# A change to a kernel

A Trainium2 kernel in raw Bass. Each change is traced through the code before it is run; then its result is given, and at the end why.

## The inputs

The reference program's inputs, by name, type and shape:

~~~text
x: float32 [1, 2048, 256]
ctx_1024: float32 [1, 1601, 256]
L0_attn_w_qkv: float32 [768, 256]
L0_attn_w_out: float32 [256, 256]
L0_attn_b_out: float32 [256]
L0_xattn_w_cq: float32 [256]
L0_xattn_b_cq: float32 []
L0_xattn_w_c: float32 [256]
L0_xattn_b_c: float32 []
L0_xattn_w_q: float32 [256]
L0_xattn_b_q: float32 []
L0_xattn_W_l: float32 [256, 1024]
L0_xattn_b_l: float32 [256]
L0_ffn_Wm: float32 [256, 256]
L0_ffn_bm: float32 [256]
L0_ffn_expert_emb: float32 [32, 16]
L0_ffn_W1: float32 [16, 32, 128]
L0_ffn_b1: float32 [16, 128]
L0_ffn_W2: float32 [16, 128, 32]
L0_ffn_b2: float32 [16, 32]
L0_ffn_Wo: float32 [256, 256]
L0_ffn_bo: float32 [256]
~~~

## The kernel

This version passes the check below. Parts that the changes do not touch are left out, as marked.

~~~python
from contextlib import ExitStack
import concourse.bass as bass
from concourse import mybir
F32 = mybir.dt.float32
F32R = mybir.dt.float32r
BF16 = mybir.dt.bfloat16
ALU = mybir.AluOpType
ACT = mybir.ActivationFunctionType
AX = mybir.AxisListType
P = 128
T = 2048
D = 256
KD = D // P
NB = T // P
CH = 512
NC = T // CH
BPC = CH // P
LN_EPS = 1e-5
NH, HD = 16, 16
HG = 4
# ... lines 21 to 25 left out
KROWS = HD * len(Q_PART)
MROWS = KROWS + 3
L = 1601
LB = (L + P - 1) // P
LLAST = L - (LB - 1) * P
LPAD = L + L % 2
FH, FD = 8, 32
NE, EI = 16, 128
EG = 4
NEG = NE // EG
# ... lines 36 to 39 left out
def at(i, n=1):
    return bass.ds(i, n)
# ... lines 42 to 48 left out
    def __init__(self, eng, sem, base=0):
        self.eng, self.sem, self.base, self.n = eng, sem, base, 0
# ... lines 51 to 58 left out
class Phase:
# ... lines 60 to 66 left out
    def sb(self, name, shape, dt=F32):
        return self.stack.enter_context(self.nc.sbuf_tensor(f"{self.name}_{name}", shape, dt))
    def ps(self, name, shape, dt=F32):
        return self.stack.enter_context(self.nc.psum_tensor(f"{self.name}_{name}", shape, dt))
    def sem(self, name):
# ... lines 72 to 100 left out
class Turn:
    def __init__(self, ph, name, banks, ident):
        self.banks, self.ident = banks, ident
        self.turned, self.high_done, self.low_done = (
            ph.sem(f"{name}_{n}") for n in ("turned", "high_done", "low_done"))
    def turn(self, pe, src, c, k, ready=None):
# ... lines 107 to 111 left out
        for j in range(BPC):
            last = pe.transpose(self.banks[n % 2][:, j * P:(j + 1) * P], src[:, c * BPC + j, k * P:(k + 1) * P],
                                self.ident[:, :])
        last.then_inc(self.turned, 1)
    def high(self, act, hi, c, k, plain=None):
# ... lines 117 to 121 left out
    def low(self, dve, hi, lo, c, k):
        n = c * KD + k
        dve.wait_ge(self.high_done, n + 1)
        dve.tensor_tensor(lo, self.banks[n % 2], hi, ALU.subtract).then_inc(self.low_done, 1)
def phase_qkv(nc, io, keep):
    with Phase(nc, "qkv") as ph:
# ... lines 128 to 134 left out
        banks = ph.ps("banks", [P, 8, CH])
        ln = LayerNorm(ph, "ln")
        turn = Turn(ph, "turn", (banks[:, 0, :], banks[:, 1, :]), ident)
        w_in, wh_done, w_split, qk_ready, p1_ready, r1_ready, p2_ready, p3_ready, v_ready, v_out, v_out_act = map(ph.sem, (
            "w_in", "wh_done", "w_split", "qk_ready", "p1_ready", "r1_ready", "p2_ready", "p3_ready", "v_ready", "v_out", "v_out_act"))
        x_in = [ph.sem(f"x_in{c}") for c in range(NC)]
        stored = [ph.sem(f"stored{n}") for n in range(3)]
# ... lines 142 to 146 left out
        def _(sp):
# ... lines 148 to 150 left out
            for n in range(NQ):
                ft, c = n % FT, n // FT
                sp.wait_ge(p3_ready, n + 1)
                sp.dma_start(io["qk_parts"][ft // KD, :, at((ft % KD) * P, P), tokens(c)].rearrange("a p t -> p a t"),
                             parts[:, n % 3, :, :]).then_inc(stored[n % 3], 16)
            for s in range(3):
                sp.wait_ge(stored[s], 16 * len(range(s, NQ, 3)))
        @block.gpsimd
        def _(pool):
# ... lines 160 to 164 left out
            pool.tensor_tensor(wl[:, :, :], w[:, :, :], wh[:, :, :], ALU.subtract).then_inc(w_split, 1)
        @block.vector
        def _(dve):
# ... lines 168 to 179 left out
            def low(c):
# ... lines 181 to 199 left out
        def _(act):
            def first(n):
                act.wait_ge(qk_ready, n + 1)
                if n >= 3:
                    act.wait_ge(stored[n % 3], 16 * (n // 3))
                act.activation(parts[:, n % 3, 0, :], banks[:, QB + n % 3, :], ACT.Copy).then_inc(p1_ready, 1)
            def second(n):
                act.wait_ge(r1_ready, n + 1)
                act.activation(parts[:, n % 3, 1, :], rem[:, n % 3, :], ACT.Copy).then_inc(p2_ready, 1)
            def high(c):
# ... lines 210 to 257 left out
def phase_attention(nc, io, keep):
    with Phase(nc, "att") as ph:
# ... lines 260 to 268 left out
        NTURN = 3 * HG * NB // 2
# ... lines 270 to 273 left out
        banks = ph.ps("banks", [P, 8, CH])
        S, M, O, R = 0, 4, 6, 7
        rowbank = banks[0:NTURN, R, :].bitcast(BF16)
        const_in, stack_in, ones_ready, pmax_ready, vg_zero, m_ready, m_done, chain_s, nm_split, nmT_ready, \
            nmT_copied, nm_in, vg_ready, s_ready, exp_done, pv_done, o_copied, o_turned, o_scaled, rden_ready, constb_in = map(ph.sem, (
# ... lines 279 to 289 left out
        def _(sp):
# ... lines 291 to 300 left out
            for g in range(NG):
                sp.wait_ge(nmT_copied, g + 1)
                for part in range(3):
                    for turn, a, b in NROW[part]:
                        first = (turn * NTURN + a - part * HG * NB) * P
# ... lines 306 to 308 left out
        def _(pool):
            for dst, name in ((identb, "ident"), (mask_qk, "mask_qk"), (mask_kq, "mask_kq")):
                pool.dma_start(dst[:, :], io[name]).then_inc(constb_in, 16)
            pool.memset(kst[KROWS:MROWS, :], 1.0).then_inc(ones_ready, 1)
        @block.tensor
        def _(pe):
            def max_tile(r, u):
# ... lines 316 to 322 left out
                last = pe.matmul(out, qst[0:KROWS, at(r * (HG * T) + h * T + qb * P, P)],
                                 kst[0:KROWS, at(r * (HG * T) + h * T + c * CH, width)], start=True, stop=not diagonal)
                if diagonal:
                    last = pe.matmul(out[:, width - P:width], identb[:, :], mask_qk[:, :], start=False, stop=True)
                last.then_inc(m_ready, 1)
            def turn_maxima(r):
                pe.wait_ge(nm_split, r + 1)
                columns = npart[:, :, :].rearrange("p a n -> p (a n)")
                for half in range(2):
                    last = pe.transpose(rowbank[:, half * P:(half + 1) * P], columns[:, half * NTURN:(half + 1) * NTURN],
                                        identb[:, :])
                last.then_inc(nmT_ready, 1)
            def scores(g, s, pair):
                qc, kb, off = steps[s]
                if s >= 1:
                    pe.wait_ge(exp_done, g * (2 * NS) + 2 * (s - 1) + pair + 1)
                for h in (2 * pair, 2 * pair + 1):
                    out = banks[:, S + h, off:CH]
                    diagonal = kb >= BPC * qc
                    last = pe.matmul(out, kst[0:MROWS, at(g * (HG * T) + h * T + kb * P, P)],
                                     qst[0:MROWS, at(g * (HG * T) + h * T + qc * CH + off, CH - off)],
                                     start=True, stop=not diagonal)
                    if diagonal:
                        last = pe.matmul(out[:, 0:P], identb[:, :], mask_kq[:, :], start=False, stop=True)
                last.then_inc(s_ready, 1)
            def values(g, s):
# ... lines 349 to 354 left out
                for h in range(HG):
                    last = pe.matmul(banks[32 * h:32 * h + 32, O, off:CH], vg[:, kb, h, :], prob[:, s % 3, h, off:CH],
                                     start=kb == 0, stop=kb == BPC * qc + BPC - 1)
                last.then_inc(pv_done, 1)
            def turn_output(g, qc, both):
# ... lines 360 to 363 left out
                for j in range(BPC):
                    last = pe.transpose(banks[:, R, j * P:(j + 1) * P], osb[:, qc % 2, j * P:(j + 1) * P], ident[:, :])
                last.then_inc(o_turned, 1)
# ... lines 367 to 404 left out
        def _(act):
            def round_(loop):
                for s in range(NS):
# ... lines 408 to 410 left out
                    for pair in range(2):
                        act.wait_ge(s_ready, g * (2 * NS) + 2 * s + pair + 1)
# ... lines 413 to 427 left out
        def _(dve):
# ... lines 429 to 433 left out
            def split_maxima(r):
# ... lines 435 to 441 left out
                dve.tensor_tensor(npart[:, 2, :], nrem[:, :], npart[:, 1, :], ALU.subtract).then_inc(nm_split, 1)
# ... lines 443 to 449 left out
            def scale_output(g, qc):
# ... lines 451 to 454 left out
                dve.tensor_tensor(keep["attn"][:, qc * BPC:(qc + 1) * BPC, at(g * (HG * HD), HG * HD)]
                                  .rearrange("p b (h d) -> p b h d", h=HG), turned[:, :, :, 0:HD],
                                  rden[:, :, :].unsqueeze(3).broadcast_to([P, BPC, HG, HD]), ALU.mult).then_inc(o_scaled, 1)
# ... lines 458 to 487 left out
def phase_projection(nc, io, keep):
    x1, cn, cT, ch, cl = (keep[n] for n in ("x1", "cn", "cT", "ch", "cl"))
    with Phase(nc, "proj") as ph:
# ... lines 491 to 493 left out
        banks = ph.ps("banks", [P, 8, CH])
# ... lines 495 to 497 left out
        w_in, x_in, wh_done, w_split, xb_done, o_ready, o_added = map(ph.sem, (
# ... lines 499 to 507 left out
        def _(pool):
            pool.wait_ge(x_in, 32)
            for b in range(NB):
                pool.tensor_tensor(x1[:, b, :], x1[:, b, :], bias[:, :], ALU.add).then_inc(xb_done, 1)
        @block.vector
        def _(dve):
# ... lines 514 to 516 left out
            dve.tensor_tensor(wl[:, :, :], w[:, :, :], wh[:, :, :], ALU.subtract).then_inc(w_split, 1)
# ... lines 518 to 525 left out
            for c in range(NC):
                for b in range(c * BPC, (c + 1) * BPC):
                    dve.wait_ge(o_ready, b + 1)
                    dve.wait_ge(xb_done, b + 1)
                    dve.tensor_tensor(x1[:, b, :], banks[:, 4 + b % 2, 0:D], x1[:, b, :], ALU.add).then_inc(o_added, 1)
# ... lines 531 to 582 left out
def phase_cross(nc, io, keep):
    cT = keep["cT"]
    with Phase(nc, "cross") as ph:
# ... lines 586 to 592 left out
        banks = ph.ps("banks", [P, 8, CH])
        S, R, O = 0, 4, 6
        GROUPS = [list(range(t, min(t + 4, LB))) for t in range(0, LB, 4)]
        NGR = len(GROUPS)
        rows = lambda t: P if t < LB - 1 else LLAST
        in_, q_in, split_s, split_done, cw_s, cw_ready, s_ready, nm_ready, exp_done, turned, high_done, low_done, \
            o_ready, r_ready, o_done, qT_split = map(ph.sem, (
# ... lines 600 to 611 left out
        def _(pool):
# ... lines 613 to 616 left out
            pool.tensor_tensor(ql[:, 0:LB - 1, :], q[:, 0:LB - 1, :], qh[:, 0:LB - 1, :], ALU.subtract).then_inc(split_done, 1)
            pool.tensor_tensor(ql[0:LLAST, LB - 1, :], q[0:LLAST, LB - 1, :], qh[0:LLAST, LB - 1, :],
                               ALU.subtract).then_inc(split_done, 1)
        @block.vector
        def _(dve):
            def weigh(i, first=False):
                for k in range(KD):
                    dve.tensor_scalar(cw[:, k, :], cT[:, k, at(i * P, P)], wcol[:, 0, k:k + 1], wcol[:, 1, k:k + 1],
                                      ALU.mult, ALU.add).then_inc(cw_s, 1)
                dve.wait_ge(cw_s, i * 3 + 2)
                dve.tensor_copy(cwh[:, :, :], cw[:, :, :]).then_inc(cw_s, 1)
                dve.wait_ge(cw_s, i * 3 + 3)
                dve.tensor_tensor(cwl[:, :, :], cw[:, :, :], cwh[:, :, :], ALU.subtract).then_inc(cw_ready, 1)
# ... lines 630 to 633 left out
            def low(i):
                for g, ts in enumerate(GROUPS):
                    dve.wait_ge(high_done, i * NGR + g + 1)
                    r = rows(ts[-1])
                    dve.tensor_tensor(pTl[0:r, ts[0]:ts[-1] + 1, :], banks[0:r, R + g % 2, 0:len(ts) * P]
                                      .rearrange("p (t c) -> p t c", c=P), pTh[0:r, ts[0]:ts[-1] + 1, :],
                                      ALU.subtract).then_inc(low_done, 1)
            def normalise(i):
                dve.reciprocal(rtotal[:, at(i)], total[:, at(i)]).then_inc(r_ready, 1)
                dve.wait_ge(r_ready, i + 1)
                dve.wait_ge(o_ready, i + 1)
                dve.tensor_scalar(keep["c2q"][:, at(i), :].rearrange("p a d -> p (a d)"), banks[:, O, 0:D],
                                  rtotal[:, at(i)], None, ALU.mult).then_inc(o_done, 1)
# ... lines 647 to 651 left out
            dve.tensor_tensor(qTl[:, :, :], qT[:, :, :], qTh[:, :, :], ALU.subtract).then_inc(qT_split, 1)
# ... lines 653 to 665 left out
        def _(act):
            def exponent(i):
                act.wait_ge(nm_ready, i + 1)
                act.activation(prob[:, :], banks[:, S:S + 4, :].rearrange("p b c -> p (b c)")[:, 0:L], ACT.Exp,
                               bias=keep["nmax"][:, at(i)], accum_out=total[:, at(i)]).then_inc(exp_done, 1)
            def high(i):
# ... lines 672 to 682 left out
        def _(pe):
            CHUNKS = [(a, min(a + CH, LPAD)) for a in range(0, LPAD, CH)]
            def score(i, chunk, first=False):
# ... lines 686 to 690 left out
                last = split_product(pe, banks[:, S + chunk, 0:b - a],
                                     [(cwh[:, k, :], cwl[:, k, :], qTh[:, k, a:b], qTl[:, k, a:b]) for k in range(KD)])
                if chunk == len(CHUNKS) - 1:
                    last.then_inc(s_ready, 1)
            def turn(i, g, first=False):
# ... lines 696 to 699 left out
                for n, t in enumerate(GROUPS[g]):
                    last = pe.transpose(banks[0:rows(t), R + g % 2, n * P:(n + 1) * P], prob[:, t * P:t * P + rows(t)],
                                        ident[:, :])
                last.then_inc(turned, 1)
            def attend(i):
                pe.wait_ge(low_done, (i + 1) * NGR)
                pe.wait_ge(o_done, FREE + i)
                split_product(pe, banks[:, O, 0:D], [(pTh[0:rows(t), t, :], pTl[0:rows(t), t, :], qh[0:rows(t), t, :],
                                                      ql[0:rows(t), t, :]) for t in range(LB)]).then_inc(o_ready, 1)
# ... lines 709 to 726 left out
def phase_fuse(nc, io, keep):
    x1, cn, cT, ch, cl, c2q = (keep[n] for n in ("x1", "cn", "cT", "ch", "cl", "c2q"))
    with Phase(nc, "fuse") as ph:
# ... lines 730 to 740 left out
        banks = ph.ps("banks", [P, 8, CH])
# ... lines 742 to 744 left out
        in_, chain_s, w_split, xb_done, mul_done, mh_done, ml_done, z_ready, z_added, sm, sm_e, sm_pe, w_fused = map(ph.sem, (
            "in", "dve_chain", "w_split", "xb_done", "mul_done", "mh_done", "ml_done", "z_ready", "z_added", "sm",
            "sm_e", "sm_pe", "w_fused"))
        SM = 6
# ... lines 749 to 759 left out
        def _(pool):
            pool.wait_ge(in_, 128)
            for b in range(NB):
                pool.tensor_tensor(x1[:, b, :], x1[:, b, :], bias[:, :], ALU.add).then_inc(xb_done, 1)
        @block.vector
        def _(dve):
# ... lines 766 to 773 left out
            chain.link(dve.tensor_tensor(smax[:, :], rowc[:, :], keep["nmax"][:, :], ALU.subtract))
            for n in range(3):
                chain.link(dve.tensor_scalar(smax[:, :], smax[:, :], bs[:, n:n + 1], None, ALU.add))
            dve.tensor_reduce(one[:, 0:1], smax[:, :], AX.X, ALU.max).then_inc(sm, 1)
            low_parts = slice(KD, 3 * KD)
            chain.link(dve.tensor_copy(wh[:, low_parts, :], w[:, low_parts, :]))
            dve.tensor_tensor(wl[:, low_parts, :], w[:, low_parts, :], wh[:, low_parts, :], ALU.subtract).then_inc(w_split, 1)
# ... lines 781 to 787 left out
            dve.tensor_scalar(q2c[0:1, :], banks[0:1, SM + 1, 0:D], one[0:1, 4:5], None, ALU.mult).then_inc(sm, 1)
            dve.wait_ge(sm_pe, 5)
            chain.link(dve.tensor_copy(q2col[:, :], banks[:, SM, 256:256 + KD]))
            for k in range(KD):
                chain.then(dve.scalar_tensor_tensor(out=w[:, k, :], in0=w[:, 3 * KD + k, :], scalar=q2col[:, k:k + 1],
                                                    in1=w[:, k, :], op0=ALU.mult, op1=ALU.add))
            chain.wait()
            chain.link(dve.tensor_copy(wh[:, 0:KD, :], w[:, 0:KD, :]))
            dve.tensor_tensor(wl[:, 0:KD, :], w[:, 0:KD, :], wh[:, 0:KD, :], ALU.subtract).then_inc(w_fused, 1)
            def low_q(c):
                for k in range(KD):
# ... lines 799 to 802 left out
                    dve.tensor_tensor(mul[:, k, :], turn_q.banks[n % 2], cT[:, k, tokens(c)], ALU.mult).then_inc(mul_done, 1)
                    turn_q.low(dve, qTh[:, c % 2, k, :], qTl[:, c % 2, k, :], c, k)
                for k in range(KD):
                    dve.wait_ge(mh_done, c * KD + k + 1)
                    dve.tensor_tensor(ml[:, c % 2, k, :], mul[:, k, :], mh[:, c % 2, k, :], ALU.subtract).then_inc(ml_done, 1)
            def low_n(c):
                for k in range(KD):
                    turn_n.low(dve, keep["nh"][:, k, tokens(c)], keep["nl"][:, k, tokens(c)], c, k)
            low_q(0)
            for c in range(NC):
                if c + 1 < NC:
                    low_q(c + 1)
                for b in range(c * BPC, (c + 1) * BPC):
                    dve.wait_ge(z_ready, b + 1)
                    dve.wait_ge(xb_done, b + 1)
                    dve.tensor_tensor(x1[:, b, :], banks[:, 4 + b % 2, 0:D], x1[:, b, :], ALU.add).then_inc(z_added, 1)
# ... lines 819 to 825 left out
        def _(act):
            act.wait_ge(sm, 3)
            act.activation(e[:, :], smax[:, :], ACT.Exp, bias=one[:, 2:3], accum_out=one[:, 3:4]).then_inc(sm_e, 1)
            def high_q(c):
                for k in range(KD):
                    if c >= 2:
                        act.wait_ge(z_ready, (c - 1) * BPC)
                    turn_q.high(act, qTh[:, c % 2, k, :], c, k)
# ... lines 834 to 836 left out
            def high_n(c):
                for k in range(KD):
                    turn_n.high(act, keep["nh"][:, k, tokens(c)], c, k)
# ... lines 840 to 848 left out
        def _(pe):
# ... lines 850 to 856 left out
            for b in range(NB):
                last = pe.matmul(banks[0:1, SM + 1, 0:D], e[:, b:b + 1], cn[:, b, :], start=b == 0, stop=b == NB - 1)
            last.then_inc(sm_pe, 1)
            pe.wait_ge(sm, 4)
            for k in range(KD):
                last = pe.matmul(banks[:, SM, 256 + k:257 + k], q2c[0:1, k * P:(k + 1) * P], ones[0:1, 0:1],
                                 start=True, stop=True)
            last.then_inc(sm_pe, 1)
# ... lines 865 to 870 left out
            def fuse(c):
# ... lines 872 to 876 left out
                for b in range(c * BPC, (c + 1) * BPC):
                    if b >= 2:
                        pe.wait_ge(z_added, b - 1)
                    tok, own = slice(b * P, (b + 1) * P), slice((b % BPC) * P, (b % BPC + 1) * P)
                    terms = [(ch[:, k, tok], cl[:, k, tok], wh[:, k, :], wl[:, k, :]) for k in range(KD)]
                    terms += [(qTh[:, c % 2, k, own], qTl[:, c % 2, k, own], wh[:, KD + k, :], wl[:, KD + k, :])
                              for k in range(KD)]
                    terms += [(mh[:, c % 2, k, own], ml[:, c % 2, k, own], wh[:, 2 * KD + k, :], wl[:, 2 * KD + k, :])
# ... lines 885 to 894 left out
def phase_route(nc, io, keep):
    nh, nl, stack, wT = (keep[n] for n in ("nh", "nl", "stack", "wT"))
    with Phase(nc, "route") as ph:
        ident, identb = ph.sb("ident", [P, P]), ph.sb("identb", [P, P], BF16)
        w, wh, wl = ph.sb("w", [P, KD, D]), ph.sb("wh", [P, KD, D], F32R), ph.sb("wl", [P, KD, D], F32R)
        HE = FH * NE
        gw, gh, gl = ph.sb("gw", [P, HE // 2]), ph.sb("gh", [P, HE // 2], F32R), ph.sb("gl", [P, HE // 2], F32R)
        bcol, iota = ph.sb("bcol", [P, KD]), ph.sb("iota", [P, NE])
        th, tl = ph.sb("th", [P, 2, CH], F32R), ph.sb("tl", [P, 2, CH], F32R)
        G = BPC * FH
        row = {n: ph.sb(n, [P, G, NE]) for n in ("shifted", "expd", "prob", "eq", "cand", "first", "rest", "second", "wgt", "rem")}
        col = {n: ph.sb(n, [P, G]) for n in ("max", "sum", "rsum", "top", "pick")}
        parts = ph.sb("parts", [P, BPC, FH // 2, 3, 2 * NE], BF16)
        banks = ph.ps("banks", [P, 8, CH])
        X, GB, TB = 0, 2, 4
        in_, chain_s, w_split, h_ready, th_done, tl_done, stacked0, stacked1, g_ready, shifted, expd, w1_done, rem_done, \
            w2_done, w3_done, turned, copied, identb_in = map(ph.sem, (
                "in", "dve_chain", "w_split", "h_ready", "th_done", "tl_done", "stacked0", "stacked1", "g_ready", "shifted",
                "expd", "w1_done", "rem_done", "w2_done", "w3_done", "turned", "copied", "identb_in"))
# ... lines 914 to 916 left out
        def _(sp):
            for dst, name in ((ident, "ident"), (gw, "gate"), (bcol, "bm"), (iota, "iota")):
                sp.dma_start(dst[:, :], io[name]).then_inc(in_, 16)
            sp.dma_start(w[:, :, :], io["wm"].rearrange("(k p) f -> p k f", p=P)).then_inc(in_, 16)
            for n in range(KD * NC):
# ... lines 922 to 924 left out
                for rows, src in enumerate((th, tl, th)):
                    for h in range(4):
                        sp.dma_start(stack[rows * FD:(rows + 1) * FD, n, h, :].bitcast(F32),
# ... lines 928 to 935 left out
        def _(dve):
# ... lines 937 to 940 left out
            dve.tensor_tensor(wl[:, :, :], w[:, :, :], wh[:, :, :], ALU.subtract).then_inc(w_split, 1)
            dve.tensor_tensor(gl[:, :], gw[:, :], gh[:, :], ALU.subtract).then_inc(w_split, 1)
            def spread(a):
                return a[:, :].unsqueeze(2).broadcast_to([P, G, NE])
            def pick(probs, out):
                chain.link(dve.tensor_reduce(col["top"][:, :], probs[:, :, :], AX.X, ALU.max))
                chain.link(dve.tensor_tensor(row["eq"][:, :, :], probs[:, :, :], spread(col["top"]), ALU.is_equal))
                chain.link(dve.tensor_tensor(row["cand"][:, :, :], row["eq"][:, :, :],
                                             iota[:, :].unsqueeze(1).broadcast_to([P, G, NE]), ALU.mult))
                chain.link(dve.tensor_reduce(col["pick"][:, :], row["cand"][:, :, :], AX.X, ALU.max))
                chain.link(dve.tensor_tensor(out[:, :, :], row["cand"][:, :, :], spread(col["pick"]), ALU.is_equal))
            def pair(n):
                dve.wait_ge(th_done, n + 1)
                dve.scalar_tensor_tensor(out=tl[:, n % 2, :], in0=banks[:, X + n % 2, :], scalar=bcol[:, n % KD:n % KD + 1],
                                         in1=th[:, n % 2, :], op0=ALU.add, op1=ALU.subtract).then_inc(tl_done, 1)
            for c in range(NC):
                for k in range(KD):
                    pair(c * KD + k)
# ... lines 959 to 961 left out
                dve.tensor_tensor(row["shifted"][:, :, :], gates, spread(col["max"]), ALU.subtract).then_inc(shifted, 1)
                dve.wait_ge(expd, c + 1)
                chain.link(dve.tensor_reduce(col["sum"][:, :], row["expd"][:, :, :], AX.X, ALU.add))
                chain.link(dve.reciprocal(col["rsum"][:, :], col["sum"][:, :]))
                chain.link(dve.tensor_tensor(row["prob"][:, :, :], row["expd"][:, :, :], spread(col["rsum"]), ALU.mult))
                pick(row["prob"], row["first"])
                chain.link(dve.scalar_tensor_tensor(out=row["rest"][:, :, :], in0=row["first"][:, :, :], scalar=-2.0,
                                                    in1=row["prob"][:, :, :], op0=ALU.mult, op1=ALU.add))
                pick(row["rest"], row["second"])
                chain.link(dve.tensor_tensor(row["first"][:, :, :], row["first"][:, :, :], row["second"][:, :, :], ALU.add))
                if c >= 1:
                    dve.wait_ge(rem_done, c)
                dve.tensor_tensor(row["wgt"][:, :, :], row["first"][:, :, :], row["prob"][:, :, :], ALU.mult).then_inc(w1_done, 1)
                dve.wait_ge(w2_done, 2 * c + 1)
                wide = lambda n: row[n][:, :, :].rearrange("p (b q h) e -> p b q (h e)", b=BPC, q=FH // 2)
                dve.tensor_tensor(wide("rem"), wide("wgt"), parts[:, :, :, 0, :], ALU.subtract).then_inc(rem_done, 1)
                dve.wait_ge(w2_done, 2 * c + 2)
                dve.tensor_tensor(parts[:, :, :, 2, :], wide("rem"), parts[:, :, :, 1, :], ALU.subtract).then_inc(w3_done, 1)
        @block.scalar
        def _(act):
            act.wait_ge(in_, 80)
            for c in range(NC):
# ... lines 984 to 992 left out
                wide = lambda n: row[n][:, :, :].rearrange("p (b q h) e -> p b q (h e)", b=BPC, q=FH // 2)
# ... lines 994 to 996 left out
                act.activation(parts[:, :, :, 0, :], wide("wgt"), ACT.Copy).then_inc(w2_done, 1)
                act.wait_ge(rem_done, c + 1)
                act.activation(parts[:, :, :, 1, :], wide("rem"), ACT.Copy).then_inc(w2_done, 1)
                act.wait_ge(turned, c + 1)
                for q in range(FH // 2):
                    src = banks[0:96, TB + q // 2, :].bitcast(BF16)[:, (q % 2) * CH:(q % 2 + 1) * CH]
                    act.activation(wT[:, c * 2 + q // 2, q % 2, :], src, ACT.Copy).then_inc(copied, 1)
        @block.tensor
        def _(pe):
# ... lines 1006 to 1008 left out
            def product(c):
                for k in range(KD):
# ... lines 1011 to 1013 left out
                    feat = slice(k * P, (k + 1) * P)
                    split_product(pe, banks[:, X + n % 2, :], [(wh[:, j, feat], wl[:, j, feat], nh[:, j, tokens(c)],
                                                                nl[:, j, tokens(c)]) for j in range(KD)]).then_inc(h_ready, 1)
            def gate(c):
                pe.wait_ge(tl_done, (c + 1) * KD)
                for b in range(BPC):
                    for k in range(KD):
                        tok, at_ = slice(b * P, (b + 1) * P), b * P + k * (HE // 2)
                        last = split_product(pe, banks[:, GB + c % 2, at_:at_ + HE // 2],
                                             [(th[:, k, tok], tl[:, k, tok], gh[:, :], gl[:, :])])
                last.then_inc(g_ready, 1)
            def turn(c):
                pe.wait_ge(w3_done, c + 1)
                if c >= 1:
                    pe.wait_ge(copied, c * (FH // 2))
                for q in range(FH // 2):
                    dst = banks[0:96, TB + q // 2, :].bitcast(BF16)
                    for b in range(BPC):
                        last = pe.transpose(dst[:, (q % 2) * CH + b * P:(q % 2) * CH + (b + 1) * P],
                                            parts[:, b, q, :, :].rearrange("p a e -> p (a e)"), identb[:, :])
                last.then_inc(turned, 1)
            product(0)
            for c in range(NC):
                gate(c)
                if c + 1 < NC:
                    product(c + 1)
                turn(c)
def phase_experts(nc, io, keep):
    nh, nl, stack, wT, x2 = (keep[n] for n in ("nh", "nl", "stack", "wT", "x1"))
    acc = keep["v"][:, 0:8, :].rearrange("p (q h c) d -> p q h (c d)", q=2, h=2)
    prod = keep["v"][:, 8:16, :].rearrange("p (q h c) d -> p q h (c d)", q=2, h=2)
    hid0 = keep["attn"][:, :, :].rearrange("p (e h c) d -> p e h (c d)", e=EG, h=2)
    high, low = (a[:, :, :].rearrange("p k t -> p (k t)") for a in (nh, nl))
    R = KD * NC
    NST = 2 * NEG
    NX = NST * EG
    with Phase(nc, "ffn") as ph:
        w1 = ph.sb("w1", [96, NE, EI], F32R)
        w2 = ph.sb("w2", [P, NE, FD])
        b1, b2 = ph.sb("b1", [P, NE]), ph.sb("b2", [P, NEG])
        spread_w = ph.sb("spread_w", [96, 2 * NEG, P], BF16)
        sum_w = ph.sb("sum_w", [P, FD])
        wo, woh, wol = ph.sb("wo", [P, KD, D]), ph.sb("woh", [P, KD, D], F32R), ph.sb("wol", [P, KD, D], F32R)
        bias = ph.sb("bias", [P, D])
        hid1 = ph.sb("hid1", [P, EG, 2, CH])
        hid = (hid0, hid1)
# ... lines 1060 to 1072 stand in the diff
        @block.sync
        def _(sp):
            for dst, name in ((w1f, "w1"), (b1[:, :], "b1"), (b2[:, :], "b2"), (sum_w[:, :], "sum_w")):
                sp.dma_start(dst, io[name]).then_inc(in_, 16)
            sp.dma_start(w2[:, :, :], io["w2"]).then_inc(in_, 16)
            sp.dma_start(bias[:, :], io["bo"].partition_broadcast(P)).then_inc(wo_in, 16)
            sp.dma_start(wo[:, :, :], io["wo"].rearrange("(k p) f -> p k f", p=P)).then_inc(wo_in, 16)
            for c in range(NC):
                sp.wait_ge(out_added, (c + 1) * BPC)
                sp.dma_start(io["out"][c * CH:(c + 1) * CH, :].rearrange("(b p) d -> p b d", p=P),
                             x2[:, c * BPC:(c + 1) * BPC, :]).then_inc(stored, 16)
            sp.wait_ge(stored, 16 * NC)
        @block.gpsimd
        def _(pool):
            pool.dma_start(spread_w[:, :, :], io["spread_w"]).then_inc(spread_in, 16)
            pool.wait_ge(wo_in, 32)
            for b in range(NB):
# ... lines 1090 to 1096 stand in the diff
            with pool.Fori(0, R) as r:
                for n in range(NST):
                    if n % NEG:
                        add(r, n)
        @block.tensor
# ... lines 1102 to 1158 stand in the diff
                    pe.wait_ge(out_added, b - 1)
                terms = []
                for k in range(KD):
                    own = at(((b // BPC) * KD + k) * CH + (b % BPC) * P, P)
                    terms.append((high[:, own], low[:, own], woh[:, k, :], wol[:, k, :]))
                split_product(pe, banks[:, A + b % 2, 0:D], terms).then_inc(out_ready, 1)
        @block.scalar
        def _(act):
            def gelu(r, n, e):
# ... lines 1168 to 1175 stand in the diff
            act.wait_ge(in_, 80)
            for n in range(NST):
                for e in range(EG):
                    gelu(0, n, e)
            with act.Fori(1, R) as r:
                for n in range(NST):
                    for e in range(EG):
# ... lines 1183 to 1196 stand in the diff
                    elif g < 3:
                        wait_from(dve, added, r * 6 + 3 * q, r)
# ... lines 1199 to 1221 stand in the diff
            dve.tensor_tensor(w1[64:96, :, :].rearrange("p e i -> p (e i)"), w1f[64:96, :],
                              w1[64:96, :, :].rearrange("p e i -> p (e i)"), ALU.subtract).then_inc(w1_ready, 1)
            dve.wait_ge(w1_ready, 1)
            dve.wait_ge(wo_in, 32)
            dve.tensor_copy(woh[:, :, :], wo[:, :, :]).then_inc(wo_split, 1)
            dve.wait_ge(wo_split, 1)
            dve.tensor_tensor(wol[:, :, :], wo[:, :, :], woh[:, :, :], ALU.subtract).then_inc(wo_split, 1)
# ... lines 1229 to 1238 stand in the diff
                dve.tensor_tensor(x2[:, b, :], banks[:, A + b % 2, 0:D], x2[:, b, :], ALU.add).then_inc(out_added, 1)
def split_product(pe, out, terms, start=True, stop=True):
    n = 0
    for ah, al, bh, bl in terms:
        for a, b in ((ah, bh), (ah, bl), (al, bh)):
            last = pe.matmul(out, a, b, start=start and n == 0, stop=stop and n == 3 * len(terms) - 1)
            n += 1
    return last
def program(nc, io, stop_after=99):
    keep = {}
    with ExitStack() as stack:
        def sb(name, shape, dt=F32):
            keep[name] = stack.enter_context(nc.sbuf_tensor("keep_" + name, shape, dt))
        for name in ("v", "attn"):
            sb(name, [P, NB, D])
        phase_qkv(nc, io, keep)
        phase_attention(nc, io, keep)
        keep["cn"], keep["c2q"] = keep["v"], keep["attn"]
        sb("x1", [P, NB, D])
        sb("ch", [P, KD, T], F32R)
        sb("cl", [P, KD, T], F32R)
        keep["nh"], keep["nl"] = keep["ch"], keep["cl"]
        with ExitStack() as inner:
            keep["cT"] = inner.enter_context(nc.sbuf_tensor("keep_cT", [P, KD, T], F32))
            keep["nmax"] = inner.enter_context(nc.sbuf_tensor("keep_nmax", [P, NB], F32))
            phase_projection(nc, io, keep)
            phase_cross(nc, io, keep)
            phase_fuse(nc, io, keep)
        sb("stack", [96, KD * NC, 4, CH], F32R)
        sb("wT", [96, KD * NC, 2, CH], BF16)
        phase_route(nc, io, keep)
        phase_experts(nc, io, keep)
def host_inputs(inputs):
    import numpy as np
    g = {k: np.asarray(v) for k, v in inputs.items()}
    c = np.ascontiguousarray
    a = {"x": g["x"][0], "ctx": g["ctx_1024"][0], "ctxT": g["ctx_1024"][0].T,
         "wqkvT": g["L0_attn_w_qkv"].T, "ident": np.eye(P, dtype=np.float32)}
    a["ones"] = np.ones((P, P), np.float32)
    a["ctxT"] = np.pad(a["ctxT"], ((0, 0), (0, LPAD - L)))
    a["woutT"], a["b_out"] = g["L0_attn_w_out"].T, g["L0_attn_b_out"]
    a["wlT"], a["b_l"] = g["L0_xattn_W_l"].T, g["L0_xattn_b_l"]
    a["w_c"] = g["L0_xattn_w_c"]
    for n in ("w_cq", "w_q"):
# ... lines 1283 to 1293 left out
    a["w1"] = np.tile(f("W1").transpose(1, 0, 2).reshape(FD, NE * EI), (3, 1))
    a["b1"], a["w2"] = f("b1").T, f("W2").transpose(1, 0, 2)
    a["b2"] = f("b2").reshape(NEG, EG * FD).T
    a["sum_w"] = np.tile(np.eye(FD, dtype=np.float32), (EG, 1))
    spread = np.zeros((3, 2, NE, 2, NEG, EG, FD), np.float32)
    for h in range(2):
        for e in range(NE):
            spread[:, h, e, h, e // EG, e % EG, :] = 1.0
    a["spread_w"] = spread.reshape(96, 2 * NEG, P)
# ... lines 1303 to 1324 left out
~~~

## The check

Each version is built for the chip and then run in the instruction-level simulator with its race detector on. The run must end, and the outputs must be finite and agree with the reference within bounds. A version can fail by a data race, a semaphore race, a deadlock, NaN or inf, wrong values, a read of memory that it has not written, or a refusal by the build. The simulator fills memory that was never written with NaN and refuses most reads of bytes that still belong to an earlier tile.

## Change 1, to the kernel above

~~~diff
--- before.py
+++ after.py
@@ -1060,13 +1060,23 @@
         wide = ph.sb("wide", [P, 2, 2, CH])
         w1f = wide[0:96, :, :, :].rearrange("p a h c -> p (a h c)")
         banks = ph.ps("banks", [P, 8, CH])
-        A, B, W, C = 0, 4, 6, 7
+        combined = ph.sb("combined", [P, CH])
+        A, B, W = 0, 6, 7
         in_, wo_in, w1_split, w1_ready, wo_split, a_ready, gelu_done, b_ready, wide_ready, wide_copied, prod_ready, \
-            added, sum_ready, comb_high, comb_low, x_ready, out_ready, out_added, stored, spread_in = map(ph.sem, (
+            added, sum_ready, comb_out, comb_high, comb_low, x_ready, out_ready, out_added, stored, spread_in = map(ph.sem, (
                 "in", "wo_in", "w1_split", "w1_ready", "wo_split", "a_ready", "gelu_done", "b_ready", "wide_ready",
-                "wide_copied", "prod_ready", "added", "sum_ready", "comb_high", "comb_low", "x_ready", "out_ready",
+                "wide_copied", "prod_ready", "added", "sum_ready", "comb_out", "comb_high", "comb_low", "x_ready", "out_ready",
                 "out_added", "stored", "spread_in"))
         block = ph.stack.enter_context(nc.Block())
+        NHALF = 2 * NST
+        COMBINE = (13, 5)
+        def back(r, j, by):
+            return (r, j - by) if j >= by else (r - 1, j - by + NHALF)
+        def pair_of(x):
+            return x % 3
+        def earlier_tiles(x):
+            last = x - 3 if x >= 3 else max(y for y in range(NX) if pair_of(y) == x) - NX
+            return last + 1
         def wait_from(eng, sem, value, r):
             if not isinstance(r, int) or value > 0:
                 eng.wait_ge(sem, value)
@@ -1090,7 +1100,7 @@
                 pool.tensor_tensor(x2[:, b, :], x2[:, b, :], bias[:, :], ALU.add).then_inc(x_ready, 1)
             def add(r, n):
                 q = n // NEG
-                pool.wait_ge(prod_ready, r * (2 * NST) + 2 * n + 2)
+                pool.wait_ge(prod_ready, r * NHALF + 2 * n + 2)
                 if n % NEG >= 2:
                     pool.wait_ge(added, r * 6 + 3 * q + n % NEG - 1)
                 pool.tensor_tensor(acc[:, q, :, :], acc[:, q, :, :], prod[:, n % 2, :, :], ALU.add).then_inc(added, 1)
@@ -1102,57 +1112,62 @@
         def _(pe):
             def first(r, n, e):
                 x = n * EG + e
-                wait_from(pe, gelu_done, r * NX + x - 1, r)
+                wait_from(pe, gelu_done, r * NX + earlier_tiles(x), r)
                 g = n % NEG
                 for h in range(2):
-                    last = pe.matmul(banks[:, A + 2 * (x % 2) + h, :], w1[:, g * EG + e, :],
+                    last = pe.matmul(banks[:, A + 2 * pair_of(x) + h, :], w1[:, g * EG + e, :],
                                      stack[0:96, at(r), 2 * (n // NEG) + h, :].rearrange("p a t -> p (a t)"), start=True, stop=True)
                 last.then_inc(a_ready, 1)
-            def widen(r, n, h):
-                wait_from(pe, wide_copied, r * (2 * NST) + 2 * n + h, r)
+            def widen(r, i, combined_before=None):
+                n, h = i // 2, i % 2
+                wait_from(pe, wide_copied, r * NHALF + i, r)
+                if combined_before is not None:
+                    pe.wait_ge(comb_out, combined_before)
                 pe.matmul(banks[:, W, :], spread_w[:, h * NEG + n % NEG, :],
                           wT[:, at(r), n // NEG, :].rearrange("p a t -> p (a t)"), start=True, stop=True).then_inc(wide_ready, 1)
-            def second(r, n, h):
+            def second(r, i):
+                n, h = i // 2, i % 2
                 if h == 0:
                     pe.wait_ge(gelu_done, r * NX + (n + 1) * EG)
-                wait_from(pe, prod_ready, r * (2 * NST) + 2 * n + h - 1, r)
+                wait_from(pe, prod_ready, r * NHALF + i, r)
                 for e in range(EG):
-                    last = pe.matmul(banks[32 * e:32 * e + 32, B + h, :], w2[:, (n % NEG) * EG + e, :],
+                    last = pe.matmul(banks[32 * e:32 * e + 32, B, :], w2[:, (n % NEG) * EG + e, :],
                                      hid[n % 2][:, e, h, :], start=True, stop=True)
                 last.then_inc(b_ready, 1)
-            def combine(r, q):
+            def combine(r, q, copied):
                 pe.wait_ge(added, r * 6 + 3 * q + 3)
-                if q == 0:
-                    wait_from(pe, comb_low, r, r)
+                pe.wait_ge(wide_copied, copied)
                 for h in range(2):
                     hh = 2 * q + h
-                    last = pe.matmul(banks[32 * hh:32 * hh + 32, C, :], sum_w[:, :], acc[:, q, h, :], start=True, stop=True)
+                    last = pe.matmul(banks[32 * hh:32 * hh + 32, W, :], sum_w[:, :], acc[:, q, h, :], start=True, stop=True)
                 last.then_inc(sum_ready, 1)
             def round_(loop, lone=False):
-                for n in range(NST):
+                for j in range(NHALF):
                     r = fresh(pe, loop, R - 1, 1)
-                    for h in range(2):
-                        first(r, n, 2 * h)
-                        first(r, n, 2 * h + 1)
-                        if n or not lone:
-                            before = (r, n - 1) if n else (r - 1, NST - 1)
-                            widen(*before, h)
-                            second(*before, h)
-                    if n == 2 and not lone:
-                        combine(r - 1, 1)
-                    if n == 6:
-                        combine(r, 0)
+                    for e in range(2):
+                        first(r, j // 2, 2 * (j % 2) + e)
+                    combined_before = None
+                    if j == COMBINE[0]:
+                        combine(r, 0, r * NHALF + j - 1)
+                        combined_before = 2 * r + 1
+                    if j == COMBINE[1] and not lone:
+                        combine(r - 1, 1, r * NHALF + j - 1)
+                        combined_before = 2 * r
+                    if j >= 2 or not lone:
+                        second(*back(r, j, 2))
+                    if j >= 1 or not lone:
+                        widen(*back(r, j, 1), combined_before)
             pe.wait_ge(in_, 80)
             pe.wait_ge(spread_in, 16)
             pe.wait_ge(w1_ready, 1)
             round_(0, lone=True)
             with pe.Fori(1, R) as r:
                 round_(r)
-            for h in range(2):
-                widen(R - 1, NST - 1, h)
-                second(R - 1, NST - 1, h)
-            combine(R - 1, 1)
-            pe.wait_ge(comb_low, R)
+            second(R - 1, NHALF - 2)
+            widen(R - 1, NHALF - 1)
+            second(R - 1, NHALF - 1)
+            combine(R - 1, 1, R * NHALF)
+            pe.wait_ge(comb_low, 2 * R)
             pe.wait_ge(wo_split, 2)
             for b in range(NB):
                 if b >= 2:
@@ -1168,8 +1183,8 @@
                 x = n * EG + e
                 act.wait_ge(a_ready, r * NX + x + 1)
                 if e == 0:
-                    wait_from(act, b_ready, r * (2 * NST) + 2 * n - 2, r)
-                pair = A + 2 * (x % 2)
+                    wait_from(act, b_ready, r * NHALF + 2 * n - 2, r)
+                pair = A + 2 * pair_of(x)
                 ex = (n % NEG) * EG + e
                 act.activation(hid[n % 2][:, e, :, :], banks[:, pair:pair + 2, :], ACT.Gelu,
                                bias=b1[:, ex:ex + 1]).then_inc(gelu_done, 1)
@@ -1183,14 +1198,14 @@
                         gelu(r, n, e)
         @block.vector
         def _(dve):
-            def copy_wide(r, n, h):
-                dve.wait_ge(wide_ready, r * (2 * NST) + 2 * n + h + 1)
-                wait_from(dve, prod_ready, r * (2 * NST) + 2 * n + h - 3, r)
-                dve.tensor_copy(wide[:, n % 2, h, :], banks[:, W, :]).then_inc(wide_copied, 1)
-            def weigh(r, n, h):
+            def copy_wide(r, i):
+                dve.wait_ge(wide_ready, r * NHALF + i + 1)
+                wait_from(dve, prod_ready, r * NHALF + i - 3, r)
+                dve.tensor_copy(wide[:, (i // 2) % 2, i % 2, :], banks[:, W, :]).then_inc(wide_copied, 1)
+            def weigh(r, i):
+                n, h = i // 2, i % 2
                 q, g = n // NEG, n % NEG
-                dve.wait_ge(b_ready, r * (2 * NST) + 2 * n + h + 1)
-                dve.wait_ge(wide_copied, r * (2 * NST) + 2 * n + h + 1)
+                dve.wait_ge(wide_copied, r * NHALF + i + 1)
                 if h == 0:
                     if g == 0:
                         wait_from(dve, sum_ready, 2 * r + q - 1, r)
@@ -1199,23 +1214,36 @@
                     else:
                         dve.wait_ge(added, r * 6 + 3 * q + 1)
                 dst = acc[:, q] if g == 0 else prod[:, n % 2]
-                dve.scalar_tensor_tensor(out=dst[:, h, :], in0=banks[:, B + h, :], scalar=b2[:, g:g + 1],
+                dve.wait_ge(b_ready, r * NHALF + i + 1)
+                dve.scalar_tensor_tensor(out=dst[:, h, :], in0=banks[:, B, :], scalar=b2[:, g:g + 1],
                                          in1=wide[:, n % 2, h, :], op0=ALU.add, op1=ALU.mult).then_inc(prod_ready, 1)
-            def split_combined(r):
-                dve.wait_ge(sum_ready, 2 * r + 2)
-                dve.tensor_copy(high[:, at(r * CH, CH)], banks[:, C, :]).then_inc(comb_high, 1)
-                dve.wait_ge(comb_high, r + 1)
-                dve.tensor_tensor(low[:, at(r * CH, CH)], banks[:, C, :], high[:, at(r * CH, CH)], ALU.subtract).then_inc(comb_low, 1)
+            def copy_combined(r, q):
+                dve.wait_ge(sum_ready, 2 * r + q + 1)
+                wait_from(dve, comb_low, 2 * r + q, r)
+                rows = slice(64 * q, 64 * q + 64)
+                dve.tensor_copy(combined[rows, :], banks[rows, W, :]).then_inc(comb_out, 1)
+            def split_combined(r, q):
+                rows, own = slice(64 * q, 64 * q + 64), at(r * CH, CH)
+                dve.wait_ge(comb_out, 2 * r + q + 1)
+                dve.tensor_copy(high[rows, own], combined[rows, :]).then_inc(comb_high, 1)
+                dve.wait_ge(comb_high, 2 * r + q + 1)
+                dve.tensor_tensor(low[rows, own], combined[rows, :], high[rows, own], ALU.subtract).then_inc(comb_low, 1)
             def round_(loop, lone=False):
-                for n in range(NST):
+                for j in range(NHALF):
                     r = fresh(dve, loop, R - 1, 1)
-                    if n or not lone:
-                        for h in range(2):
-                            before = (r, n - 1) if n else (r - 1, NST - 1)
-                            copy_wide(*before, h)
-                            weigh(*before, h)
-                    if n == 3 and not lone:
-                        split_combined(r - 1)
+                    now = None
+                    if j == COMBINE[0]:
+                        now = (r, 0)
+                    if j == COMBINE[1] and not lone:
+                        now = (r - 1, 1)
+                    if now:
+                        copy_combined(*now)
+                    if j >= 2 or not lone:
+                        weigh(*back(r, j, 2))
+                    if j >= 1 or not lone:
+                        copy_wide(*back(r, j, 1))
+                    if now:
+                        split_combined(*now)
             dve.wait_ge(in_, 80)
             dve.tensor_copy(w1[:, :, :].rearrange("p e i -> p (e i)"), w1f).then_inc(w1_split, 1)
             dve.wait_ge(w1_split, 1)
@@ -1229,10 +1257,11 @@
             round_(0, lone=True)
             with dve.Fori(1, R) as r:
                 round_(r)
-            for h in range(2):
-                copy_wide(R - 1, NST - 1, h)
-                weigh(R - 1, NST - 1, h)
-            split_combined(R - 1)
+            weigh(R - 1, NHALF - 2)
+            copy_wide(R - 1, NHALF - 1)
+            weigh(R - 1, NHALF - 1)
+            copy_combined(R - 1, 1)
+            split_combined(R - 1, 1)
             for b in range(NB):
                 dve.wait_ge(out_ready, b + 1)
                 dve.wait_ge(x_ready, b + 1)
~~~

### Trace

1. Hunks in order.
 - Setup: new SBUF `combined` [128, 512] F32. `A, B, W = 0, 6, 7` and C is gone. New semaphore `comb_out`; new helpers `back`, `pair_of`, `earlier_tiles`; `NHALF`=16, `COMBINE`=(13, 5).
 - Pool `add`: constant renamed only.
 - PE: `first` rotates over three bank pairs. `widen` and `second` are indexed by half-step i. B is one bank. `combine` writes W. The loop has 16 half-steps. The tail waits `comb_low` 2R.
 - ACT `gelu`: pair from `pair_of`.
 - DVE: `copy_wide`/`weigh` by i, `b_ready` wait moved later, new `copy_combined`, `split_combined` by halves, new loop and tail.
 Constants: R=8, NST=8, NEG=4, EG=4, NX=32.

2. Space. `keep`: v, attn, x1, ch, cl at 16384 each = 81920; stack 65536; wT 16384; sum 163840 (cT and nmax have left). Phase: w1 8192, w2 2048, b1 64, b2 16, spread_w 2048, sum_w 128, wo/woh/wol 6144, bias 1024, hid1 16384, wide 8192 = 44240; `combined` 2048 makes 46288. The total is 210128 bytes per partition. The Trainium skill's SBUF page gives about 208 KiB usable, so about 2,700 bytes remain; rounding of the three small tensors cannot use that up.

3. PSUM banks. Pairs occupy 0-1, 2-3, 4-5; B is 6, W is 7: eight banks, disjoint. No printed use of C remains; the output products use `A + b % 2`, banks 0 and 1.

4. Does `earlier_tiles` protect the pair when 32 is not a multiple of 3? x=0: the last y with pair 0 is 30, so -2+1 = -1, and the wait is 32r-1: tiles through 30 of the round before. x=1: y=31, wait 32r. x=2: y=29, wait 32r-2. x=3: wait 32r+1, tile 0 done. x=31: 32r+29, tile 28 done, pair 1 for both. Each names the true last user. In round 0, x=0..2 give values at or below 0 and `wait_from` skips them with integer r.

5. ACT progress. `gelu` with e=0 waits `b_ready` 16r+2n-2. For n=7 that is 12, `second` i=11, issued by PE at j=13, before the tile's own `first` at j=14. For n=0, 16r-2 is i=13 of the round before, issued at its j=15. For n=1, 16r is i=15, issued at j=1. The hid slot n%2 is thereby free. `first` at j waits on tiles up to 2j-2, issued at j-1, whose gelu needs `second` through i=j-4 at most, issued at j-2: no cycle.

6. `second(i)` runs at j=i+2. For even i it waits `gelu_done` (n+1)·4, tiles through 2i+3 = 2j-1, issued at j-1. It waits `prod_ready` 16r+i: `weigh(i-1)` has read bank 6. For i=0 of r=0 the wait is skipped; for i=0 of r=1 it needs 16, `weigh(0,15)`, which DVE runs at j=1 of round 1, while PE runs `second(1,0)` at j=2. The one B bank is serialised between PE and DVE, so no collision there.

7. `widen(i)` at j=i+1 waits `wide_copied` 16r+i, the DVE read of widen i-1. DVE `copy_wide(i)`, same j, waits `wide_ready` i+1 and `prod_ready` 16r+i-3. Its slot (i//2)%2, i%2 repeats every 4, and i-3 counts `weigh(i-4)`. `weigh(i)` comes at j=i+2 after `copy_wide(i)` at i+1, with an explicit `wide_copied` i+1 wait: the same-engine read is covered.

8. Could combine overwrite a widening not yet read? At j=13 it waits 16r+12; the last issued was i=11, from j=12. At j=5 it waits 16r+4; the last issued was i=3. Both match. Next, `widen(12)` at j=13 waits `comb_out` 2r+1, the copy of (r,0); at j=5, 2r is the copy of (r-1,1), since 2(r-1)+2 = 2r. The final combine waits 128, all of the copies. Bank W therefore has one owner at a time, and the dropped `comb_low` wait guarded only bank C.

9. Deadlock around step 13. PE: firsts 26 and 27, combine(r,0), `second(11)`, `widen(12)`. Combine needs `added` 6r+3, from `weigh` 7 at DVE j=9, and `wide_copied` from DVE j=12. DVE: `copy_combined` waits `sum_ready` 2r+1, then `weigh(11)`, `copy_wide(12)`, split. Each side needs only something earlier in the other's list. At j=5 combine(r-1,1) needs `added` 6r, from `weigh` 15 at j=1. In the lone round 0 neither engine does step 5; at its step 13 both do.

10. acc reuse. `weigh` g=0 waits `sum_ready` 2r+q-1, combine(r-1,q). For q=0 at DVE j=2 that was issued at j=13 of the round before; for q=1, i=8 at j=10, it is the combine at j=5. No cycle. prod is held by the printed `added` waits: g=3 needs 6r+3q+1, the add of g=1, fed by `prod_ready` 4, well before. The `b_ready` wait still stands immediately ahead of the only read of bank 6.

11. `combined`. q=0 writes rows 0-63, q=1 rows 64-127; matching combine outputs are quadrants 32hh, hh=2q+h. Every row read was written by `copy_combined` and waited with `comb_out` 2r+q+1. Overwriting waits `comb_low` 2r+q, all earlier splits. `low` reads `combined` and `high`, both starting at 64q, so same quadrant; the copy takes one PSUM input. `high` is read back after `comb_high` 2r+q+1. Its columns r·CH agree with the old ones, and an F32 copy changes no value.

12. Aliased start: `w1f` lies in `wide`; the first `copy_wide` comes on DVE after `wait_ge(w1_ready, 1)`, which closes the last w1f read.

13. Tail. PE: `second` 14, `widen` 15, `second` 15 (needs `weigh` 14), combine with `added` 48. DVE: `weigh` 14, `copy_wide` 15, `weigh` 15, copy, split. The lists mesh. `comb_low` ends at 16 = 2R. Banks 0 and 1 are free because `second(7,14)` waited for all 256 gelus. Each semaphore has one incrementing engine, so each count names one event.

14. `fresh` is left out; it is called 16 times per body in place of 8 with the same arguments, and its register use cannot be seen. The (r-1) values keep r at 1 or more.

15. Weighing: no fault appears. The riskiest new access is combine into bank 7 between widenings, closed by `pe.wait_ge(wide_copied, copied)` before and `pe.wait_ge(comb_out, combined_before)` after. The forecast is a pass, the remainder resting on register pressure and the about 2,700 spare bytes.

Verdict before the run: it passes the check (chance of passing: 89 in 100).

### Result

The version passed the check.

## Why change 1 passed

A near version failed with a data race:

~~~text
PsumBankConflict: PSUM bank conflict (core 0): DVE READ(ffn_banks) and the earlier PE WRITE(ffn_banks) both use PSUM bank 6, partitions 0-31, and nothing orders them: the earlier instruction is PE instruction #4703 and engine DVE is only synchronized with PE instructions through #4702.
Prior Instruction I-11850 :  PE Matmult out=[dt.float32@ffn_banks_set+3328:[[4096, 32], [1, 256]]] in=[dt.float32@keep_attn_set+256:[[4096, 128], [1, 256]], dt.float32@ffn_w2_set:[[512, 128], [1, 32]]] start_tensor_calc=True stop_tensor_calc=True tile_size=(128, 32) tile_position=(0, 0) 
[cut]
~~~

From that version to this one (the hunks that bear on the fault; 4 others are left out):

~~~diff
--- before.py
+++ after.py
@@ -1131,11 +1130,9 @@
                 if h == 0:
                     pe.wait_ge(gelu_done, r * NX + (n + 1) * EG)
-                for part in range(2):
-                    cols = slice(part * HALF, (part + 1) * HALF)
-                    wait_from(pe, prod_ready, r * (2 * NHALF) + 2 * i + part - 1, r)
-                    for e in range(EG):
-                        last = pe.matmul(banks[32 * e:32 * e + 32, B, cols], w2[:, (n % NEG) * EG + e, :],
-                                         hid[n % 2][:, e, h, cols], start=True, stop=True)
-                    last.then_inc(b_ready, 1)
+                wait_from(pe, prod_ready, r * NHALF + i, r)
+                for e in range(EG):
+                    last = pe.matmul(banks[32 * e:32 * e + 32, B, :], w2[:, (n % NEG) * EG + e, :],
+                                     hid[n % 2][:, e, h, :], start=True, stop=True)
+                last.then_inc(b_ready, 1)
             def combine(r, q, copied):
                 pe.wait_ge(added, r * 6 + 3 * q + 3)
@@ -1218,9 +1215,7 @@
                         dve.wait_ge(added, r * 6 + 3 * q + 1)
                 dst = acc[:, q] if g == 0 else prod[:, n % 2]
-                for part in range(2):
-                    cols = slice(part * HALF, (part + 1) * HALF)
-                    dve.wait_ge(b_ready, r * (2 * NHALF) + 2 * i + part + 1)
-                    dve.scalar_tensor_tensor(out=dst[:, h, cols], in0=banks[:, B, cols], scalar=b2[:, g:g + 1],
-                                             in1=wide[:, n % 2, h, cols], op0=ALU.add, op1=ALU.mult).then_inc(prod_ready, 1)
+                dve.wait_ge(b_ready, r * NHALF + i + 1)
+                dve.scalar_tensor_tensor(out=dst[:, h, :], in0=banks[:, B, :], scalar=b2[:, g:g + 1],
+                                         in1=wide[:, n % 2, h, :], op0=ALU.add, op1=ALU.mult).then_inc(prod_ready, 1)
             def copy_combined(r, q):
                 dve.wait_ge(sum_ready, 2 * r + q + 1)
~~~

Change 1 shrinks the expert output from two banks to bank 6 alone, so PE writes and DVE reads of that bank must alternate strictly. On the PE side `wait_from(pe, prod_ready, r * NHALF + i, r)` holds `second(i)` until `weigh(i-1)` has read the bank. On the DVE side `dve.wait_ge(b_ready, r * NHALF + i + 1)` waits for the one increment on the last of four matmuls.

The near version cut the bank into column halves with two increments. After part 0, PE went on to part 1, whose wait `2 * i + part - 1` equals 2i and asks only for `weigh(i-1)`. DVE, released by `2 * i + part + 1` = 2i+1, could read columns 0-255 meanwhile.

The message fits. I-11850 writes at 3328 = 6·512 + 256, the first matmul of part 1 (#4703), while DVE is ordered only through #4702, the last of part 0. The DVE instruction is not named, so it is likely the part 0 read.

The deciding rule comes from the Trainium skill's PSUM page: two engines on one bank and 32-partition quadrant collide even at disjoint columns. The earlier kernel used bank `B + h`, with `2 * n + h - 1` freeing each one.

The trace in hindsight. The forecast was right. Step 6 decided it: it gives bank 6 one user at a time by `prod_ready` 16r+i, and step 10 adds the `b_ready` wait before the read. Step 15 named bank 7 as the riskiest access; the near version broke on bank 6, which the trace had closed.

Step 13 is false in part: "so each count names one event". `in_` receives five DMAs (80) and `wo_in` two (32), so intermediate counts there name no single event; the printed waits ask for the full totals, so nothing breaks.

Step 5 is also false at one place: "tiles up to 2j-2" does not hold at j=0, where x=1 waits 32r, which is tile 31 of the round before, or 2j-1, as step 4 has it. That tile too is issued at j-1 and its gelu needs no later `second`, so the conclusion of no cycle stands.

The other counts recompute, including 210128 bytes and about 2,700 spare. The result settles the two open doubts, the space total and the hidden `fresh` of step 14, for the build and the simulator; the chip is not run.

To carry over. When a change makes PE and DVE share a PSUM bank, check that each engine waits for all of the other's work in that bank and quadrant; splitting it by columns orders nothing.
